# A change to a kernel

A Trainium2 kernel in raw Bass. Each change is traced through the code before it is run; then its result is given, and at the end why.

## The inputs

From the reference program:

~~~python
kernel_name = 'mk_seq_postln_d2_jaxref_r8_9a7290'
~~~

The reference program's inputs, by name, type and shape:

~~~text
L0_attn_hidden_states: float32 [8, 512, 128]
L0_attn_Wq: float32 [128, 1024]
L0_attn_Wk: float32 [128, 1024]
L0_attn_Wv: float32 [128, 1024]
L0_attn_Wo: float32 [1024, 128]
L0_attn_rel_bias_table: float32 [32, 16]
L0_ffn_gate_W: float32 [128, 8]
L0_ffn_gate_b: float32 [8]
L0_ffn_W1: float32 [8, 128, 256]
L0_ffn_b1: float32 [8, 256]
L0_ffn_W2: float32 [8, 256, 128]
L0_ffn_b2: float32 [8, 128]
L0_ffn_ln_gamma: float32 [128]
L0_ffn_ln_beta: float32 [128]
L1_attn_qkv_w: float32 [128, 384]
L1_attn_qkv_b: float32 [384]
L1_attn_qn_scale: float32 [8]
L1_attn_qn_bias: float32 [8]
L1_attn_kn_scale: float32 [8]
L1_attn_kn_bias: float32 [8]
L1_attn_ttt_gate: float32 [128, 512]
L1_attn_ttt_val: float32 [128, 512]
L1_attn_ttt_proj: float32 [512, 128]
L1_attn_proj_w: float32 [128, 128]
L1_attn_proj_b: float32 [128]
L1_ffn_norm_weight: float32 [128]
L1_ffn_router_weight: float32 [16, 128]
L1_ffn_router_bias: float32 [16]
L1_ffn_fc1_weight: float32 [16, 512, 128]
L1_ffn_fc1_bias: float32 [16, 512]
L1_ffn_fc2_weight: float32 [16, 128, 512]
L1_ffn_fc2_bias: float32 [16, 128]
~~~

## The kernel

This version passes the check below. Parts that the changes do not touch are left out, as marked.

~~~python
from contextlib import ExitStack
import math
import numpy as np
import concourse.bass as bass
from concourse import mybir
from concourse.alu_op_type import AluOpType as ALU
F32 = mybir.dt.float32
F32R = mybir.dt.float32r
FP16 = mybir.dt.float16
BF16 = mybir.dt.bfloat16
I32 = mybir.dt.int32
U32 = mybir.dt.uint32
ACT = mybir.ActivationFunctionType
AX = mybir.AxisListType
P = 128
D = 128
# ... lines 17 to 54 left out
def attention(core, ins, keep):
    nc = core.nc
    x, ident, wo, bias = (keep[k] for k in ("x", "ident", "wo", "bias"))
# ... lines 58 to 68 left out
    with ExitStack() as st:
# ... lines 70 to 83 left out
        bank = lambda name: core.ps(st, name, [P, SEQ])
# ... lines 85 to 140 left out
        def _(pe):
# ... lines 142 to 188 left out
            def scores(p, i):
                if is_pair(p):
                    if i == 0:
                        if p == 0:
                            keep_busy(pe, turn_ps[1], ident, 10)
# ... lines 194 to 264 left out
            keep_busy(pe, turn_ps[1], ident, 8)
# ... lines 266 to 270 left out
            keep_busy(pe, turn_ps[1], ident, 12)
# ... lines 272 to 446 left out
    def __init__(self, core, st, scales=1, ends=None):
# ... lines 448 to 500 left out
def keep_busy(pe, bank, ident, n):
    for _ in range(n):
        pe.transpose(bank[:, 0:P], ident[:, :], ident[:, :])
# ... lines 504 to 509 left out
    hot, top, gb, w1, b1_rows, ident = (keep[k] for k in ("hot", "top", "gb", "w1", "b1_rows", "ident"))
# ... lines 511 to 564 left out
        ones, before = core.sb(st, "ones", [P, P]), core.sb(st, "before", [P, P])
# ... lines 566 to 643 left out
            then(dve.tensor_tensor_scan(flat(run[:, :, :]), flat(carry_t[:, :, :]), flat(total[:, :, :]), 0.0, ALU.mult, ALU.add))
            then(dve.tensor_scalar(groups_i[:, :, :], apart(run)[:, :, :, TILES - 1], float(P - 1), None, ALU.add))
            then(dve.tensor_single_scalar(groups_i[:, :, :], groups_i[:, :, :], 7, ALU.arith_shift_right))
            then(dve.tensor_copy(groups[:, :, :], groups_i[:, :, :]))
            then(dve.tensor_tensor_scan(flat(upto[:, :, :]), flat(carry_e[:, :, :]), flat(groups[:, :, :]), 0.0, ALU.mult, ALU.add))
            then(dve.tensor_tensor(base[:, :, :], upto[:, :, :], groups[:, :, :], ALU.subtract))
            then(dve.tensor_tensor(slot[:, :, :], run[:, :, :], total[:, :, :], ALU.subtract))
            then(dve.scalar_tensor_tensor(slot[:, :, :], flat(base[:, :, :]).unsqueeze(2).to_broadcast([P, R * E_0, TILES]), float(P),
                                          slot[:, :, :], ALU.mult, ALU.add))
            then(dve.tensor_tensor(apart(slot), apart(slot), by_expert(before_ps), ALU.add))
            then(dve.tensor_tensor(apart(slot), apart(slot), by_expert(hot), ALU.mult))
            then(dve.tensor_reduce(place[:, :, :], slot[:, :, :].rearrange("p (i e) t -> p i t e", i=R), AX.X, ALU.add))
            then(dve.tensor_copy(place_i[:, :, :], place[:, :, :]))
            then(dve.tensor_single_scalar(digit_i[:, 0, :, :], place_i[:, :, :], P - 1, ALU.bitwise_and))
            then(dve.tensor_copy(low[:, :, :], digit_i[:, 0, :, :]))
            dve.tensor_scalar(minus_low[:, :], low[:, 1, :], -1.0, None, ALU.mult).then_inc(low_ready, 1)
            then(dve.tensor_single_scalar(digit_i[:, 1, :, :], place_i[:, :, :], 7, ALU.arith_shift_right))
            then(dve.tensor_copy(high[:, :, :], digit_i[:, 1, :, :]))
            over = lambda v: v.unsqueeze(2).to_broadcast([P, TILES, K])
            for i in range(R):
                then(dve.tensor_tensor(in_tile[i][:, :, :], over(high[:, i, :]), tile_no[:, :].unsqueeze(1).to_broadcast([P, TILES, K]), ALU.is_equal))
                if i == 0:
                    dve.tensor_tensor(what[0][:, :, 0, :], in_tile[0][:, :, :], over(token_tile[:, :]), ALU.mult).then_inc(what_ready, 1)
                    dve.tensor_scalar(what[0][:, :, 1, :], in_tile[0][:, :, :], token_line[:, 0:1], None, ALU.mult).then_inc(what_ready, 1)
                    dve.tensor_tensor(in_lane[0][:, :, :], low[:, 0, :].unsqueeze(2).to_broadcast([P, TILES, P]),
                                      lane[:, :].unsqueeze(1).to_broadcast([P, TILES, P]), ALU.is_equal).then_inc(in_lane_ready, 1)
                else:
                    dve.tensor_tensor(what[1][:, :, 0, :], in_tile[1][:, :, :], over(high[:, 0, :]), ALU.mult).then_inc(what_ready, 1)
                    dve.tensor_tensor(what[1][:, :, 1, :], in_tile[1][:, :, :], over(low[:, 0, :]), ALU.mult).then_inc(what_ready, 1)
            for i in range(R):
                then(dve.tensor_tensor(owned[:, i, :, :], upto[:, i, :].unsqueeze(1).to_broadcast([P, K, E_0]),
                                       tile_no[:, :].unsqueeze(2).to_broadcast([P, K, E_0]), ALU.is_le))
            then(dve.tensor_reduce(owner[:, :, :], owned[:, :, :, :], AX.X, ALU.add))
            then(dve.tensor_scalar(expert[:, :, :], owner[:, :, :], float(E_0 - 1), None, ALU.min))
            then(dve.tensor_copy(home[:, :], place[:, 1, :]))
            for i in range(R):
                dve.wait_ge(looked_up, i + 1)
                then(dve.tensor_copy(line[i][:, :], back_ps[i][:, 1, :]))
                then(dve.scalar_tensor_tensor(source[:, i, :], back_ps[i][:, 0, :], float(P), line[i][:, :], ALU.mult, ALU.add))
def experts_0(core, keep, i):
    nc = core.nc
    w1, w2, b2, ident = (keep[k] for k in ("w1", "w2", "b2", "ident"))
    source, expert = keep["source"], keep["expert"]
    table, result = (keep["x_rows"], keep["mid_rows"]) if i == 0 else (keep["mid_rows"], keep["last_rows"])
    IN_W, OUT_W = table.shape[1], result.shape[1]
    X_AT, WEIGHT_AT, SUM_AT = (0, D, D) if i == 0 else (D, 2 * D, 0)
    F, ROW_RING, X_RING, W_RING = H_0 // P, 4, 8, 3
    with ExitStack() as st:
        ring = lambda name, shape, k, dt=F32: [core.sb(st, f"{name}{j}", shape, dt) for j in range(k)]
        xg, row = ring("xg", [P, IN_W], X_RING), ring("row", [P, OUT_W], ROW_RING)
        own, xgT, hT, y = ring("own", [P, W1_W], W_RING), ring("xgT", [P, P], 2), ring("hT", [P, F, P], 2), ring("y", [P, D], 2)
        bank = lambda name: [core.ps(st, f"{name}{j}", [P, 512]) for j in range(2)]
        x_ps, y_ps = bank("x_ps"), bank("y_ps")
        h_ps = [[core.ps(st, f"h_ps{j}_{f}", [P, 512]) for f in range(F)] for j in range(2)]
        names = ("x_turned", "x_ready", "own_ready", "h_done", "hT_by_act", "hT_by_dve", "y_done", "y_ready", "row_ready")
        (x_turned, x_ready, own_ready, h_done, hT_by_act, hT_by_dve, y_done, y_ready, row_ready) = (core.sem(n) for n in names)
        gathered, sent = [core.sem(f"gathered{j}") for j in range(X_RING)], [core.sem(f"sent{j}") for j in range(ROW_RING)]
        block = st.enter_context(nc.Block())
        live = lambda m: 0 <= m < SLOT_TILES
        STEPS = SLOT_TILES + 2
        def experts_of(eng, m):
            _, four = nc.values_load_multi_w_load_instructions(
                expert[0:1, i, m:m + 4], engines=[eng.engine], min_val=0, max_val=E_0 - 1,
                skip_runtime_bounds_check_because="places_0 writes the smaller of a count and E_0 - 1")
            return four
        @block.gpsimd
        def _(pool):
            if i == 0:
                pool.wait_ge(keep["x_out"], 64)
            for n in range(SLOT_TILES):
                r = n % X_RING
                if n >= X_RING:
                    pool.wait_ge(row_ready, n - X_RING + 1)
                pool.indirect_dma_start(out=xg[r][:, :], out_offset=None, in_=table,
                                        in_offset=bass.IndirectOffsetOnAxis(ap=source[:, i, n:n + 1], axis=0)).then_inc(gathered[r], 16)
        @block.tensor
        def _(pe):
            def turn_rows(n):
                pe.wait_ge(gathered[n % X_RING], 16 * (n // X_RING + 1))
                if n >= 2:
                    pe.wait_ge(x_ready, n - 1)
                pe.transpose(x_ps[n % 2][:, 0:P], xg[n % X_RING][:, 0:D], ident[:, :]).then_inc(x_turned, 1)
            def first_layer(m):
                pe.wait_ge(own_ready, m + 1)
                pe.wait_ge(x_ready, m + 1)
                if m >= 2:
                    pe.wait_ge(hT_by_act, m - 1)
                    pe.wait_ge(hT_by_dve, m - 1)
                for f in range(F):
                    mm = pe.matmul(h_ps[m % 2][f][:, 0:P], own[m % W_RING][:, f * P:(f + 1) * P], xgT[m % 2][:, :], start=True, stop=True)
                mm.then_inc(h_done, 1)
            def second_layer(m, e):
                pe.wait_ge(hT_by_act, m + 1)
                pe.wait_ge(hT_by_dve, m + 1)
                if m >= 2:
                    pe.wait_ge(y_ready, m - 1)
                for f in range(F):
                    mm = pe.matmul(y_ps[m % 2][:, 0:D], hT[m % 2][:, f, :], w2[:, bass.ds(F * e + f, 1), :].rearrange("p a d -> p (a d)"),
                                   start=(f == 0), stop=(f == F - 1))
# ... lines 743 to 754 stand in the diff
        @block.scalar
        def _(act):
            four = None
            def copy_own(n):
                nonlocal four
                if n % 4 == 0:
                    four = experts_of(act, n)
                if n >= W_RING:
                    act.wait_ge(hT_by_act, n - W_RING + 1)
                    act.wait_ge(hT_by_dve, n - W_RING + 1)
                act.copy(own[n % W_RING][:, :], flat(w1[:, bass.ds(four[n % 4], 1), :])).then_inc(own_ready, 1)
            def hidden(m):
                act.wait_ge(h_done, m + 1)
                if m >= 2:
                    act.wait_ge(y_done, m - 1)
                act.activation(hT[m % 2][:, 0, :], h_ps[m % 2][0][:, 0:P], ACT.Relu,
                               bias=own[m % W_RING][:, H_0:H_0 + 1]).then_inc(hT_by_act, 1)
            if i == 0:
                act.wait_ge(keep["w_in"], 80)
            copy_own(0)
            copy_own(1)
            for n in range(STEPS):
                if live(n):
                    act.wait_ge(x_turned, n + 1)
                    if n >= 2:
                        act.wait_ge(h_done, n - 1)
                    act.copy(xgT[n % 2][:, :], x_ps[n % 2][:, 0:P]).then_inc(x_ready, 1)
                if live(n - 1):
                    hidden(n - 1)
                if live(n + 2):
                    copy_own(n + 2)
        @block.vector
        def _(dve):
            def hidden(m):
                dve.wait_ge(h_done, m + 1)
                if m >= 2:
                    dve.wait_ge(y_done, m - 1)
                dve.tensor_scalar(hT[m % 2][:, 1, :], h_ps[m % 2][1][:, 0:P], own[m % W_RING][:, H_0 + 1:H_0 + 2], 0.0,
                                  ALU.add, ALU.max).then_inc(hT_by_dve, 1)
            def add_row(m, e):
                rows, r = xg[m % X_RING], m % ROW_RING
                x_row, weight = rows[:, X_AT:X_AT + D], rows[:, WEIGHT_AT:WEIGHT_AT + 1]
                dve.wait_ge(y_done, m + 1)
                dve.tensor_tensor(y[m % 2][:, :], y_ps[m % 2][:, 0:D], flat(b2[:, bass.ds(e, 1), :]), ALU.add).then_inc(y_ready, 1)
                dve.wait_ge(y_ready, m + 1)
                if m >= ROW_RING:
                    dve.wait_ge(sent[r], 16 * (m // ROW_RING))
                if i == 0:
                    dve.scalar_tensor_tensor(row[r][:, 0:D], y[m % 2][:, :], 0.5, x_row, ALU.mult, ALU.add)
                    dve.tensor_copy(row[r][:, 2 * D:], rows[:, WEIGHT_AT + 1:])
                dve.scalar_tensor_tensor(row[r][:, SUM_AT:SUM_AT + D], y[m % 2][:, :], weight, x_row, ALU.mult, ALU.add).then_inc(row_ready, 1)
            if i == 0:
                dve.wait_ge(keep["w_in"], 80)
            for n in range(1, STEPS):
                if live(n - 1):
                    hidden(n - 1)
                if live(n - 2):
                    if (n - 2) % 4 == 0:
                        four = experts_of(dve, n - 2)
                    add_row(n - 2, four[(n - 2) % 4])
        @block.sync
        def _(sp):
            for m in range(SLOT_TILES):
                r = m % ROW_RING
                sp.wait_ge(row_ready, m + 1)
                sp.dma_start(result.rearrange("(j p) w -> p j w", p=P)[:, m, :], row[r][:, :]).then_inc(sent[r], 16)
            for r in range(ROW_RING):
                sp.wait_ge(sent[r], 16 * (SLOT_TILES // ROW_RING))
TTT_HEADS, HD = 16, 8
HID = 512
HC = HID // P
def home_ttt(core, st, keep):
    keep["gate"], keep["val"], keep["projT"] = (core.sb(st, n, [P, HID]) for n in ("gate", "valw", "projT"))
    keep["proj"] = core.sb(st, "proj", [P, HC, D])
    keep["v"] = core.sb(st, "v", [P, TILES, D])
    keep["ones"], keep["shift_columns"] = core.sb(st, "ones", [P, P]), core.sb(st, "shift_columns", [P, 2])
    keep["shift"] = core.sb(st, "shift", [P, 2 * D])
    keep["k_parts"] = keep["q_parts"] = [core.sb(st, f"turned_{half}", [P, N_TOK], F32R) for half in ("hi", "lo")]
def finish_and_project(core, ins, keep, gamma, beta):
    nc = core.nc
    x, ident, qk, v, ones, turned = (keep[k] for k in ("x", "ident", "qk", "v", "ones", "k_parts"))
    ALL_W, ALL_B, V_AT, HEADS_2 = 5 * D, 8 * D, 4 * D, 2 * TTT_HEADS
    with ExitStack() as st:
# ... lines 838 to 848 left out
        bank = lambda name: core.ps(st, name, [P, 512])
        x_ps, k_ps, qk_ps, v_ps = bank("x_ps"), bank("k_ps"), [bank(f"qk_ps{i}") for i in range(4)], [bank(f"v_ps{i}") for i in range(2)]
# ... lines 851 to 896 left out
        def _(pe):
            def turn_x(c):
# ... lines 899 to 901 left out
                for j in range(4):
                    mm = pe.transpose(x_ps[:, j * P:(j + 1) * P], x[:, 4 * c + j, :], ident[:, :])
# ... lines 904 to 933 left out
            for i in range(2):
                mm = pe.transpose(x_ps[:, i * P:(i + 1) * P], shift[:, i * D:(i + 1) * D], ident[:, :])
# ... lines 936 to 941 left out
            keep_busy(pe, qk_ps[3], ident, 30)
# ... lines 943 to 954 left out
        def _(act):
# ... lines 956 to 963 left out
            def copy_x(c):
# ... lines 965 to 968 left out
                act.copy(xT[c % 2][:, :], x_ps[:, :]).then_inc(xT_ready, 1)
# ... lines 970 to 994 left out
            for i in range(2):
                act.copy(columns_of[:, i:i + 1], x_ps[:, i * P:i * P + 1]).then_inc(columns_ready, 1)
# ... lines 997 to 1128 left out
def enter_ffn_0(core, ins, keep, gamma, beta):
    nc = core.nc
    x, xT, ident = keep["x"], keep["xT"], keep["ident"]
    w1, w2, b2, gw, gb, g_in, w_in, x_out = (keep[k] for k in ("w1", "w2", "b2", "gw", "gb", "g_in", "w_in", "x_out"))
    LAST = Norms.GROUPS - 1
    with ExitStack() as st:
        norms = Norms(core, st)
        BANKS = 6
        bank = [core.ps(st, f"tt{i}", [P, 4, P]) for i in range(BANKS)]
# ... lines 1138 to 1202 left out
        def _(pe):
# ... lines 1204 to 1214 left out
            def logits(c):
                pe.wait_ge(*copied(c))
                for k in range(4 * c, 4 * c + 4):
                    pe.matmul(keep["logit_ps"][:, k, :], xT[:, k * P:(k + 1) * P], gw[:, :], start=True, stop=True)
                    keep_busy(pe, idle_ps, ident, 1)
            keep_busy(pe, idle_ps, ident, 32)
            for c in range(4):
                turn(c)
                keep_busy(pe, idle_ps, ident, 5)
# ... lines 1224 to 1258 left out
    qk, v, kT, ident = (keep[k] for k in ("qk", "v", "k_parts", "ident"))
# ... lines 1260 to 1422 left out
def newton_schulz(core, keep, grad_ps):
    nc = core.nc
    ident, ones = keep["ident"], keep["ones"]
# ... lines 1426 to 1429 left out
    with ExitStack() as st:
# ... lines 1431 to 1440 left out
        x_ps = [flat(g[:, :, :]) if len(g.shape) == 3 else g[:, :] for g in grad_ps]
        s_ps = [x[:, 0:P] for x in x_ps]
        names = ("copied", "squared", "totals", "rooted", "eps_done", "inv_ready", "turned", "const_ready", "updated",
                 "a_done", "a_ready", "t_ready", "aa_done", "b_ready", "ba_done", "ba_ready",
                 "a2_done", "a2_ready", "t2_ready", "aa2_done", "b2_ready", "g_done", "g_ready",
                 "x_done", "xT_done", "x_ready", "xT_ready")
        (copied, squared, totals, rooted, eps_done, inv_ready, turned, const_ready, updated,
         a_done, a_ready, t_ready, aa_done, b_ready, ba_done, ba_ready,
         a2_done, a2_ready, t2_ready, aa2_done, b2_ready, g_done, g_ready,
         x_done, xT_done, x_ready, xT_ready) = (core.sem(n) for n in names)
# ... lines 1451 to 1456 left out
        def _(act):
            for m in range(M):
                act.activation(first[m], x_ps[m], ACT.Copy, scale=grad_scale).then_inc(copied, 1)
# ... lines 1460 to 1466 left out
            for r in range(PAIRS):
# ... lines 1468 to 1470 left out
                for m in range(M):
                    act.wait_ge(x_done, nth(r, m))
                    act.copy(Xs[r + 1][m][:, :], x_ps[m]).then_inc(x_ready, 1)
        @block.vector
        def _(dve):
# ... lines 1476 to 1520 left out
            for m, w in enumerate((gate, val, projT)):
                dve.wait_ge(x_done, nth(PAIRS, m))
                dve.scalar_tensor_tensor(w[:, :], x_ps[m], -LR, w[:, :], ALU.mult, ALU.add).then_inc(updated, 1)
# ... lines 1524 to 1527 left out
        def _(pe):
# ... lines 1529 to 1542 left out
            for r in range(PAIRS + 1):
                for m in range(M):
                    pe.wait_ge(xT_ready, nth(r, m))
                    if r:
                        pe.wait_ge(x_ready, nth(r - 1, m))
# ... lines 1548 to 1564 left out
                for m in range(M):
# ... lines 1566 to 1570 left out
                    pe.matmul(x_ps[m], left[:, :], Xs[r][m][:, :], start=True, stop=True).then_inc(x_done, 1)
# ... lines 1572 to 1578 left out
CAP = N_TOK // E_1
HALVES = CAP // P
# ... lines 1581 to 1585 left out
    x, qT, wpT, xT, rows, by_expert, ident = (keep[k] for k in ("x", "q_parts", "projT", "xT", "rows", "by_expert", "ident"))
# ... lines 1587 to 1614 left out
        through = lambda n: n < CHUNKS
# ... lines 1616 to 1897 left out
    by_expert, slots, ident = keep["by_expert"], keep["slots"], keep["ident"]
# ... lines 1899 to 1905 left out
        diff, same, before = i32("diff", [P, P]), core.sb(st, "same", [P, P]), core.sb(st, "before", [P, P])
# ... lines 1907 to 2117 left out
def experts_1(core, ins, keep, out):
    nc = core.nc
    x = keep["x"]
    slots, ident, b1_all, b2_all = (keep[k] for k in ("slots", "ident", "b1_all", "b2_all"))
# ... lines 2122 to 2124 left out
    with ExitStack() as st:
# ... lines 2126 to 2130 left out
        h_ps = [core.ps(st, f"eh_ps{i}", [P, 2, CAP]) for i in range(2)]
        x_ps = [core.ps(st, f"x_ps{i}", [P, CAP]) for i in range(2)]
        y_ps = [core.ps(st, f"y_ps{i}", [P, HALVES, D]) for i in range(2)]
        names = ("w_turned", "w1_ready", "w2_ready", "gate_ready", "x_turned", "x_ready", "h_done", "h_ready",
                 "y_done", "y_biased", "y_ready", "scattered")
        (w_turned, w1_ready, w2_ready, gate_ready, x_turned, x_ready, h_done, h_ready,
         y_done, y_biased, y_ready, scattered) = (core.sem(n) for n in names)
# ... lines 2138 to 2169 left out
        def _(pool):
# ... lines 2171 to 2178 left out
            def scatter(m):
# ... lines 2180 to 2183 left out
                pool.wait_ge(y_ready, m + 1)
# ... lines 2185 to 2201 left out
        def _(pe):
# ... lines 2203 to 2215 left out
            def turn_rows(n):
                pe.wait_ge(gathered[n % X_RING], 16 * HALVES * visit(n, X_RING))
                if n >= 2:
                    pe.wait_ge(x_ready, n - 1)
                for a in range(HALVES):
                    mm = pe.transpose(x_ps[n % 2][:, a * P:(a + 1) * P], xe[n % X_RING][:, a, 0:D], ident[:, :])
                mm.then_inc(x_turned, 1)
            def first_layer(n):
                pe.wait_ge(x_ready, n + 1)
                pe.wait_ge(w1_ready, n + 1)
                for c in range(FC):
                    if c % 2 == 0 and n >= 1:
                        pe.wait_ge(h_ready, 2 * n - 1 + c // 2)
                    mm = pe.matmul(h_ps[c // 2][:, c % 2, :], w1T[n % 2][:, c, :], xeT[n % 2][:, :], start=True, stop=True)
                    if c % 2:
                        mm.then_inc(h_done, 1)
            def second_layer(m):
# ... lines 2233 to 2236 left out
                for a in range(HALVES):
                    for c in range(FC):
                        mm = pe.matmul(y_ps[m % 2][:, a, :], hT[m % 2][:, c, a * P:(a + 1) * P], w2T[m % 3][:, c, :], start=(c == 0), stop=(c == FC - 1))
# ... lines 2240 to 2249 left out
        def _(act):
# ... lines 2251 to 2257 left out
            for n in range(E_1):
                if n >= 2:
                    act.wait_ge(y_done, n - 1)
                for c in range(FC):
                    act.wait_ge(h_done, 2 * n + c // 2 + 1)
                    g = act.activation(hT[n % 2][:, c, :], h_ps[c // 2][:, c % 2, :], ACT.Gelu, bias=b1_all[:, FC * n + c:FC * n + c + 1])
# ... lines 2264 to 2279 left out
        def _(dve):
# ... lines 2281 to 2285 left out
            def copy_rows(n):
# ... lines 2287 to 2289 left out
                dve.tensor_copy(xeT[n % 2][:, :], x_ps[n % 2][:, :]).then_inc(x_ready, 1)
                dve.wait_ge(gathered[n % X_RING], 16 * HALVES * visit(n, X_RING))
                dve.tensor_copy(gate[n % X_RING][:, :], xe[n % X_RING][:, :, D + n:D + n + 1].rearrange("p a b -> p (a b)")).then_inc(gate_ready, 1)
            def finish(m):
# ... lines 2294 to 2298 left out
                dve.tensor_tensor(y[r][:, :, :], y_ps[m % 2][:, :, :], b2_all[:, m * D:(m + 1) * D].unsqueeze(1).to_broadcast([P, HALVES, D]),
                                  ALU.add).then_inc(y_biased, 1)
                dve.wait_ge(y_biased, m + 1)
                dve.tensor_tensor(y[r][:, :, :], y[r][:, :, :], gate[m % X_RING][:, :].unsqueeze(2).to_broadcast([P, HALVES, D]), ALU.mult).then_inc(y_ready, 1)
# ... lines 2303 to 2345 left out
    core = Core(nc)
# ... lines 2347 to 2349 left out
            "ident": core.sb(st, "ident", [P, P]),
# ... lines 2351 to 2382 left out
~~~

## The check

Each version is built for the chip and then run in the instruction-level simulator with its race detector on. The run must end, and the outputs must be finite and agree with the reference within bounds. A version can fail by a data race, a semaphore race, a deadlock, NaN or inf, wrong values, a read of memory that it has not written, or a refusal by the build. The simulator fills memory that was never written with NaN and refuses most reads of bytes that still belong to an earlier tile.

## Change 1, to the kernel above

~~~diff
--- before.py
+++ after.py
@@ -743,12 +743,15 @@
                 mm.then_inc(y_done, 1)
             if i == 0:
                 pe.wait_ge(keep["w_in"], 80)
+            keep_busy(pe, y_ps[1][:, D:], ident, 24)
             for n in range(STEPS):
                 if live(n):
                     turn_rows(n)
                 if live(n - 1):
+                    keep_busy(pe, x_ps[n % 2][:, P:], ident, 2)
                     first_layer(n - 1)
                 if live(n - 2):
+                    keep_busy(pe, y_ps[n % 2][:, D:], ident, 2)
                     if (n - 2) % 4 == 0:
                         four = experts_of(pe, n - 2)
                     second_layer(n - 2, four[(n - 2) % 4])
~~~

### Trace

1. The diff, in order.
 - `keep_busy(pe, y_ps[1][:, D:], ident, 24)`, ahead of the loop: 24 transposes into columns 128..255 of `y_ps1`.
 - `keep_busy(pe, x_ps[n % 2][:, P:], ident, 2)`, after `turn_rows(n)` and before `first_layer(n - 1)`: two transposes into columns 128..255 of `x_ps[n % 2]`.
 - `keep_busy(pe, y_ps[n % 2][:, D:], ident, 2)`, ahead of `second_layer(n - 2, ...)`: two transposes into columns 128..255 of `y_ps[n % 2]`.
 - No semaphore, allocation or wait is added.

2. Shapes and operands. `bank` allocates `[P, 512]` in F32, the `ring` default elsewhere being F32 and 512 fp32 being one 2 KiB bank. `x_ps` takes 2 banks, `y_ps` 2 and `h_ps` 4, so all 8 are in use and none is spare. `bank[:, 0:P]` of a `[:, 128:]` slice is columns 128..255, in bounds. `ident` is a 128x128 SBUF operand, already used by `turn_rows`. The operands are legal, and nothing reads columns 128..255.

3. Could a transpose's flag harm an accumulation? `second_layer` runs f=0 with `start=True`, then f=1. The filler for `y_ps[n % 2]` comes before f=0 in TensorE order, and no filler lies between f=0 and f=1. `first_layer` uses `start=True, stop=True` in other banks. Clearing a bank's bits keeps its data, so columns 0..127 of `x_ps` survive. This closes on the line `start=(f == 0)`.

4. First hunk. At that time this block's `y_ps[1]` has had no matmul, and the vector queue reads it only after `dve.wait_ge(y_done, m + 1)` with m=1, i.e. `y_done` at 2. `second_layer(1)` follows the 24 transposes on TensorE, whose matmuls complete in program order. Nothing inside this block overlaps them; closed.

5. Second hunk, n=1. `turn_rows(1)` ends with `pe.transpose(x_ps[n % 2][:, 0:P], ...).then_inc(x_turned, 1)`, so `x_turned` becomes 2 once `x_ps[1]` is written. The scalar queue at n=1 waits `act.wait_ge(x_turned, n + 1)`, which is 2, and has no `h_done` wait since n < 2. It then runs `act.copy(xgT[n % 2][:, :], x_ps[n % 2][:, 0:P])`, reading `x_ps[1]`.

 Meanwhile TensorE goes straight to two transposes into `x_ps[1][:, 128:256]`. Is there a wait between? The next one is in `first_layer(0)`: `pe.wait_ge(own_ready, m + 1)` and `pe.wait_ge(x_ready, m + 1)`, both after the filler and asking only for 1. Nothing orders the filler with the copy. The increment that releases the reader directly precedes the filler.

6. Do disjoint columns save it? Both touch the same bank and all four quadrants. The Trainium skill (PSUM page) says that a TensorE write and a ScalarE read on one bank and quadrant collide even at disjoint columns, with no arbitration; guarding must go by bank and quadrant. The code itself keeps `h_ps[j][0]` and `h_ps[j][1]` in separate banks, although each uses 128 of 512 columns, and ScalarE reads one while VectorE reads the other. The suspicion stands: an unordered pair in one bank.

7. Middle trip, n=6. `turn_rows(6)` waits `x_ready` at 5, so tile 4's copy out of `x_ps[0]` is over. It raises `x_turned` to 7. ScalarE waits 7 and `h_done` at 5, which `first_layer(4)` gave in the trip before, then reads `x_ps[0]`. The filler writes `x_ps[0]` with no wait between. The same pair recurs at each n from 1 to SLOT_TILES - 1. At n=SLOT_TILES there is no turn; the filler then meets the bank of tile n-2, whose copy `first_layer(n - 2)` had already awaited, so that trip closes.

8. Third hunk, n=6. The filler writes `y_ps[0]`; its last reader is `add_row(4 - 2)`, tile 2. The wait for that read, `pe.wait_ge(y_ready, m - 1)` with m=4, i.e. 3, is inside `second_layer(4)`, after the filler. Earlier waits: `second_layer(3)` asked `y_ready` at 2 (tiles 0, 1), and `first_layer(5)` asked `hT_by_dve` at 4 (tiles 0..3). `hidden(3)` stands in VectorE trip 4, ahead of `add_row(2)` there; even `second_layer(3)`'s wait of 4 gives no more. So VectorE's read of `y_ps[0]` for tile 2 is unordered with the filler as well. From n=4 on this is a second conflict.

9. Other outcomes. Semaphore counts are unchanged, so no new cycle or shared increment arises. The written values would agree if timing were kind. Whether the detector compares bytes or banks is in no printed line, but a bank conflict counts as a race under the check.

10. Forecast: the first fault is TensorE's filler in `x_ps[1]` against ScalarE's copy at n=1, whose release comes just before the filler; the `y_ps` pair ranks second. A data race by PSUM bank conflict is expected.

Verdict before the run: it fails with a data race (chance of passing: 11 in 100).

### Result

The version failed with a data race.

~~~text
PsumBankConflict: PSUM bank conflict (core 0): Activation READ(x_ps1_244) and the earlier PE WRITE(x_ps1_244) both use PSUM bank 1, partitions 0-31, and nothing orders them: the earlier instruction is PE instruction #6195 and engine Activation is only synchronized with PE instructions through #6193.
Prior Instruction I-15634 :  PE Matmult out=[dt.float32@x_ps1_244_set+128:[[512, 128], [1, 128]]] in=[dt.float32@ident_2_set:[[128, 128], [1, 128]], dt.float32@ident_2_set:[[128, 128], [1, 128]]] start_tensor_calc=True stop_tensor_calc=True is_transpose=True tile_size=(128, 128) tile_position=(0, 0) 
Current Instruction I-17107 : ACT TensorCopy wait:S[x_turned_251]>=2 out=[dt.float32@xgT1_238_set:[[128, 128], [1, 128]]] in=[dt.float32@x_ps1_244_set:[[512, 128], [1, 128]]]  update:S[x_ready_252]++1
~~~

## Trying a fix

Step 5 found it: PE #6195, the second filler at n=1, follows the turn that raises `x_turned` to 2, ACT's wait, hence synchronized only through #6193. Fillers need banks whose readers TensorE has already awaited. Step 8's `y_ps` pair needs the same cure.

~~~diff
--- before.py
+++ after.py
@@ -749,8 +749,8 @@
                     turn_rows(n)
                 if live(n - 1):
-                    keep_busy(pe, x_ps[n % 2][:, P:], ident, 2)
+                    keep_busy(pe, h_ps[(n - 1) % 2][0][:, P:], ident, 2)
                     first_layer(n - 1)
                 if live(n - 2):
-                    keep_busy(pe, y_ps[n % 2][:, D:], ident, 2)
+                    keep_busy(pe, x_ps[(n - 1) % 2][:, P:], ident, 2)
                     if (n - 2) % 4 == 0:
                         four = experts_of(pe, n - 2)
~~~

`h_ps[(n - 1) % 2][0]` was last read by `hidden(n - 3)`, awaited in `second_layer(n - 3)`; its next reader waits for the later `h_done`. `x_ps[(n - 1) % 2]` holds tile n-1, whose copy `first_layer(n - 1)` awaited; at the last trip, the preceding trip's wait covers it. The next reader follows a later turn. Counts, waits and space stay unchanged, and no accumulation is open in either bank. A pass is likely; the opening `y_ps[1]` filler remains a small risk. Chance of passing: 93 in 100.

The patched version passed the check.

The run confirms that the patched version passes, with both fillers at their places in the trip, on banks whose readers TensorE has awaited; it was not run on a chip. It cures the fault without new waits, giving up neither a filler nor an overlap. One run covered both changed lines, so neither is proven alone, and no message ever reported the `y_ps` pair. That #6195 is the second filler is inferred from the numbers, only likely.

## Why change 1 failed

The rule, from the Trainium skill's PSUM page: order two engines' accesses per bank and quadrant, not per address. Before the change `x_ps` received only the turn, from n=2 on after `pe.wait_ge(x_ready, n - 1)`.

A chip is exposed too: the page measured a TensorE write against a ScalarE read raising `PSUM_COLLISION`; it says that a colliding reader mostly gets wrong data. This kernel was not run on one.

The trace in hindsight. Steps 5 and 6 decided it, and they hold. The message settles the doubt in step 9: the detector goes by bank and partitions, although the filler starts at +128. It also bears out the float32 bank of 512 columns in step 2.

The pair in step 8 was not reported, but the code supports it: at n=4 the filler precedes `pe.wait_ge(y_ready, m - 1)`, so tile 0's read of `y_ps[0]` is unordered with it. The patched version has no filler in `y_ps` inside the loop.

To carry over. When filler matmuls are put into unused columns of a PSUM bank, check that a wait before them orders them after the last access by another engine to the same bank and quadrants, and that no increment issued ahead of them already releases the next such access.
